# A change to a kernel

A Trainium2 kernel in Tile. Each change is traced through the code before it is run; then its result is given, and at the end why.

## The inputs

From the reference program:

~~~python
kernel_name = 'mk_decoder_preln_d1_seqx_r4_2e1123'
~~~

The reference program's inputs, by name, type and shape:

~~~text
x: float32 [32, 112, 256]
ctx_1024: float32 [32, 375, 256]
mask_BxSxS2_ik1: int32 [32, 112, 375]
L0_attn_norm1_w: float32 [256]
L0_attn_Wq: float32 [256, 256]
L0_attn_Wk: float32 [256, 256]
L0_attn_Wv: float32 [256, 256]
L0_attn_beta_w: float32 [256, 1]
L0_attn_beta_b: float32 [1]
L0_attn_Wo: float32 [256, 256]
L0_attn_alpha_logit: float32 [256]
L0_attn_norm2_w: float32 [256]
L0_attn_w_gate: float32 [256, 512]
L0_attn_w_up: float32 [256, 512]
L0_attn_w_down: float32 [512, 256]
L0_xattn_wq: float32 [256, 256]
L0_xattn_wk: float32 [256, 256]
L0_xattn_wv: float32 [256, 256]
L0_xattn_w_out: float32 [256, 256]
L0_ffn_gate_w: float32 [6, 256]
L0_ffn_gate_b: float32 [6]
L0_ffn_ew1: float32 [6, 256, 256]
L0_ffn_ew2: float32 [6, 256, 256]
L0_ffn_ew3: float32 [6, 256, 256]
L0_ffn_fc1: float32 [256, 256]
L0_ffn_fc2: float32 [256, 256]
L0_ffn_fc3: float32 [256, 256]
~~~

## The kernel

This version passes the check below. Parts that the changes do not touch are left out, as marked.

~~~python
from contextlib import ExitStack
import concourse.bass as bass
import concourse.tile as tile
from concourse import mybir
from concourse.masks import make_identity
from concourse._compat import with_exitstack
F32 = mybir.dt.float32
I32 = mybir.dt.int32
U32 = mybir.dt.uint32
AF = mybir.ActivationFunctionType
ALU = mybir.AluOpType
AX = mybir.AxisListType
PSUM = bass.MemoryType.PSUM
P = 128
GB = 4
NEG = -1.0e9
BIG = 3.0e38
@with_exitstack
def tile_decoder(ctx: ExitStack, tc: tile.TileContext, t: dict, out: bass.AP):
    nc = tc.nc
    x, ctxT, mask = t["x"], t["ctxT"], t["mask"]
    B, T, D = x.shape
    SK = ctxT.shape[2]
    H, HD = 16, 16
    NE = t["gate_wT"].shape[1]
    HID = t["w_gate"].shape[1]
    NC = D // P
    NT = GB * T
    KC = 3
    KP = SK // KC
    groups = B // GB
    SB = (groups - 1) * GB
    TM = P
    NTM = (2 * SB * T + NE * (TM - 1)) // TM
    NL = (SB * T + TM - 1) // TM
    CAP = NL * TM
    const = ctx.enter_context(tc.tile_pool(name="const", bufs=1))
    io = ctx.enter_context(tc.tile_pool(name="io", bufs=2))
    tok = ctx.enter_context(tc.tile_pool(name="tok", bufs=1))
    feat = ctx.enter_context(tc.tile_pool(name="feat", bufs=1))
    att = ctx.enter_context(tc.tile_pool(name="att", bufs=2))
    moe = ctx.enter_context(tc.tile_pool(name="moe", bufs=2))
    small = ctx.enter_context(tc.tile_pool(name="small", bufs=2))
    ps = ctx.enter_context(tc.tile_pool(name="ps", bufs=8, space=PSUM))
    dram = ctx.enter_context(tc.tile_pool(name="dram", bufs=1, space=bass.MemoryType.DRAM))
    early = ExitStack()
    dlt = early.enter_context(tc.tile_pool(name="dlt", bufs=1))
    lists = [dram.tile([NE * CAP, 1], F32, name=f"lists_{i}") for i in range(2 * GB)]
    rows = dram.tile([SB * T, D], F32, name="rows")
    results = dram.tile([2 * SB * T + NTM * TM, D], F32, name="results")
    kept = [dram.tile([GB, T, D], F32, name=f"kept_{g}") for g in range(groups - 1)]
    ctx.enter_context(tc.manual_schedule(engines={mybir.EngineType.PE}))
    spent = [0.0]
    def matmul(dst, lhsT, rhs, start=True, stop=True):
        n = 1
        for k in dst.shape[1:]:
            n *= k
        spent[0] += 2 * max(0.125, 0.017 + n / 1200)
        nc.tensor.matmul(dst, lhsT, rhs, start=start, stop=stop)
    def transpose(dst, src, one):
        spent[0] += 0.13
        nc.tensor.transpose(dst, src, one)
    def bank(name):
        return ps.tile([P, 512], F32, tag="bank", name=name)
    def load_x(g):
        xt = io.tile([T, GB, D], F32, tag="x", name=f"x_{g}", bufs=3)
        for b in range(1 if g else GB):
            some = slice(0, GB) if g else slice(b, b + 1)
            nc.sync.dma_start(out=xt[:, some], in_=x[g * GB : (g + 1) * GB][some].rearrange("b t d -> t b d"))
        return xt
    def load_ctx(b):
        cT = io.tile([P, NC, SK], F32, tag="cT", name=f"cT_{b}")
        nc.sync.dma_start(out=cT, in_=ctxT[b].rearrange("(c p) k -> p c k", p=P))
        mk = io.tile([T, SK], I32, tag="mk", name=f"mk_{b}")
        nc.sync.dma_start(out=mk, in_=mask[b])
        return cT, mk
    def weight(key):
        w = t[key]
        k, n = w.shape
        sb = const.tile([P, k // P, n], F32, tag=key, name=f"w_{key}")
        nc.sync.dma_start(out=sb, in_=w.rearrange("(c p) n -> p c n", p=P))
        return sb
    def expert_weights(e):
        for key, sb in (("ew1T", ew13[:, e, :, 0]), ("ew3T", ew13[:, e, :, 1]), ("ew2T", ew2[:, e])):
            nc.sync.dma_start(out=sb, in_=t[key][e].rearrange("(c p) n -> p c n", p=P))
    def per_feature(key):
        sb = const.tile([P, NC], F32, tag=key, name=f"v_{key}")
        nc.sync.dma_start(out=sb, in_=t[key].rearrange("(c p) -> p c", p=P))
        return sb
    x_next = load_x(0)
    n1 = per_feature("norm1_w")
    al = per_feature("alpha_logit")
    nbb = const.tile([T, 1], F32, tag="nbb", name="nbb")
    nc.sync.dma_start(out=nbb, in_=t["beta_b"].partition_broadcast(T))
    wk, wq, wv = weight("Wk"), weight("Wq"), weight("Wv")
    nwb = const.tile([T, D], F32, tag="nwb", name="nwb")
    wb = tok.tile([T, D], F32, tag="h", name="wb", bufs=3)
    nc.sync.dma_start(out=nwb, in_=t["beta_w"].rearrange("d o -> (d o)").partition_broadcast(T))
    nc.sync.dma_start(out=wb, in_=t["norm1_w"].partition_broadcast(T))
    nc.gpsimd.tensor_tensor(nwb, nwb, wb, ALU.mult)
    ctx_first = load_ctx(0)
    xwk, xwv = weight("xwkT"), weight("xwvT")
    n2 = per_feature("norm2_w")
    wo = weight("Wo")
    w_gate, w_up, w_down = weight("w_gate"), weight("w_up"), weight("w_down")
    xwq, xwo = weight("xwqT"), weight("xwoT")
    ctx_second = load_ctx(1)
    x_second = load_x(1)
    gb = const.tile([T, NE], F32, tag="gb", name="gb")
    nc.sync.dma_start(out=gb, in_=t["gate_b"].partition_broadcast(T))
    w_route = weight("gate_wT")
    fc1, fc2, fc3 = weight("fc1T"), weight("fc2T"), weight("fc3T")
    MI = t["ew1T"].shape[2]
    ident = const.tile([P, P], F32, tag="ident", name="ident")
    make_identity(nc, ident)
    causal = const.tile([T, T], F32, tag="causal", name="causal")
    nc.gpsimd.memset(causal, 1.0)
    nc.gpsimd.affine_select(
        out=causal, in_=causal, pattern=[[1, T]], compare_op=ALU.is_ge, fill=0.0, base=0, channel_multiplier=-1
    )
    sub = const.tile([P, P], F32, tag="sub", name="sub")
    nc.gpsimd.memset(sub, 0.0)
    first = sub.rearrange("p (n h) -> p n h", h=2)[:, :, 0]
    nc.gpsimd.affine_select(
        out=first, in_=first, pattern=[[-2, P // 2]], compare_op=ALU.not_equal, fill=1.0, base=-1, channel_multiplier=1
    )
    levels = []
    s = 2
    while s < T:
        n = P // (2 * s)
        lv = const.tile([P, P], F32, tag=f"lv{s}", name=f"lv{s}")
# ... lines 132 to 144 left out
    before = const.tile([T, NE, NE], F32, tag="before", name="before")
# ... lines 146 to 150 left out
    earlier = const.tile([T, T], F32, tag="earlier", name="earlier")
    nc.vector.tensor_tensor(earlier, causal, ident[:T, :T], ALU.subtract)
    ones = const.tile([T, P], F32, tag="ones", name="ones")
    nc.vector.memset(ones, 1.0)
    zeros = att.tile([TM, NE * NL], F32, tag="neg", name="zeros")
# ... lines 156 to 158 left out
    number = const.tile([T, 2, SB], F32, tag="number", name="number")
# ... lines 160 to 162 left out
    head = const.tile([P, NE], F32, tag="head", name="head")
    nc.gpsimd.iota(head, pattern=[[CAP, NE]], base=0, channel_multiplier=0, allow_small_or_imprecise_dtypes=True)
    free = const.tile([P, NE], F32, tag="free", name="free")
    nc.vector.tensor_copy(free, head)
    row_f = const.tile([T, 2, SB], F32, tag="row_f", name="row_f")
    row_i = const.tile([T, 2, SB], U32, tag="row_i", name="row_i")
    gate = const.tile([T, 2, SB], F32, tag="gate", name="gate")
    qscale = const.tile([P, 2], F32, tag="qscale", name="qscale")
    nc.vector.tensor_reduce(
        out=qscale, in_=ident.rearrange("p (j r k) -> p r j k", r=2, k=HD), axis=AX.XY, op=ALU.add
    )
    nc.vector.tensor_scalar_mul(qscale, qscale, 1.0 / HD**0.5)
    vxs = [const.tile([KP, KC, H // 2, 3, HD], F32, tag=f"vx{i}", name=f"vx{i}") for i in range(2)]
    for vx in vxs:
        nc.gpsimd.memset(vx[:, :, :, 1, :], 0.0)
    alpha = const.tile([P, NC], F32, tag="alpha", name="alpha")
    keep = const.tile([P, NC], F32, tag="keep", name="keep")
    nc.scalar.activation(alpha, al, AF.Exp, scale=-1.0)
    nc.vector.tensor_scalar_add(alpha, alpha, 1.0)
    nc.vector.reciprocal(alpha, alpha)
    nc.vector.tensor_scalar(keep, alpha, -1.0, 1.0, ALU.mult, ALU.add)
    nc.vector.tensor_scalar_mul(nbb, nbb, -1.0)
    def stat(tag, n=GB):
        return small.tile([T, n], F32, tag=tag, name=tag)
    def rsqrt_of(dst, v):
        n = v.shape[1]
        guess = stat("rs_i", n)
        nc.vector.tensor_scalar(guess.bitcast(I32), v.bitcast(I32), 1, None, ALU.logical_shift_right)
        nc.vector.tensor_scalar(guess.bitcast(I32), guess.bitcast(I32), -1.0, float(0x5F3759DF), ALU.mult, ALU.add)
        y, u = guess, stat("rs_u", n)
        for i in range(3):
            nc.vector.tensor_tensor(u, y, y, ALU.mult)
            nc.vector.scalar_tensor_tensor(u, u, -0.5, v, ALU.mult, ALU.mult)
            to = dst if i == 2 else guess
            nc.vector.scalar_tensor_tensor(to, u, 1.5, y, ALU.add, ALU.mult)
    def layernorm(dst, src, rms=None):
        st = small.tile([T, GB, 6], F32, tag="bst", name="bst")
        mv = small.tile([T, GB, 2], F32, tag="bmv", name="bmv")
        for b in range(GB):
            nc.vector.bn_stats(out=st[:, b, :], in_=src[:, b, :])
            nc.vector.bn_aggr(out=mv[:, b, :], in_=st[:, b, :])
        both = stat("both", 2 * GB)
        nc.vector.tensor_scalar_add(both[:, :GB], mv[:, :, 1], 1e-5)
        n = GB
        if rms is not None:
            nc.vector.scalar_tensor_tensor(both[:, GB:], both[:, :GB], 1e-6, mv[:, :, 1], ALU.mult, ALU.add)
            n = 2 * GB
        r = stat("rstd", 2 * GB)
        rsqrt_of(r[:, :n], both[:, :n])
        for b in range(GB):
            nc.vector.tensor_scalar(
                dst[:, b, :], src[:, b, :], mv[:, b, 0:1], r[:, b : b + 1], ALU.subtract, ALU.mult
            )
        if rms is not None:
            off = stat("off")
            nc.vector.scalar_tensor_tensor(off, mv[:, :, 0], -1.0, r[:, GB:], ALU.mult, ALU.mult)
            for b in range(GB):
                nc.scalar.activation(
                    rms[:, b, :], src[:, b, :], AF.Identity, bias=off[:, b : b + 1], scale=r[:, GB + b : GB + b + 1]
                )
    def to_features(src, scale=None):
        dst = feat.tile([P, NC, NT], F32, tag="nT", name="nT", bufs=3)
        for c in range(NC):
            pt = bank("pt")
            for b in range(GB):
                transpose(pt[:, b * T : (b + 1) * T], src[:, b, c * P : (c + 1) * P], ident[:T, :T])
            if c % 2 == 0:
                if scale is None:
                    nc.vector.tensor_copy(dst[:, c, :], pt[:, :NT])
                else:
                    nc.vector.tensor_scalar_mul(dst[:, c, :], pt[:, :NT], scale[:, c : c + 1])
            elif scale is None:
                nc.scalar.copy(dst[:, c, :], pt[:, :NT])
            else:
                nc.scalar.activation(dst[:, c, :], pt[:, :NT], AF.Copy, scale=scale[:, c : c + 1])
        return dst
    def project(dst, w, m, src):
        for c in range(NC):
            matmul(dst, w[:, c, m * P : (m + 1) * P], src[:, c, :], start=(c == 0), stop=(c == NC - 1))
    def back(dst, srcT, w, b):
        n = w.shape[1]
        for c in range(n):
            matmul(dst, srcT[:, c, b * T : (b + 1) * T], w[:, c, :], start=(c == 0), stop=(c == n - 1))
    def bcast(v, n):
        return v.unsqueeze(2).to_broadcast([v.shape[0], v.shape[1], n])
    def over_batches(m):
        return m.unsqueeze(1).to_broadcast([m.shape[0], GB, m.shape[1]])
    def delta_block(g, xt):
        a = dlt.tile([T, GB, D], F32, tag="a", name=f"a_{g}")
        h = tok.tile([T, GB, D], F32, tag="h", name=f"h_{g}", bufs=3)
        layernorm(a, xt, h)
        plain = nc.vector if g == 0 else nc.gpsimd
        hb = dlt.tile([T, GB, D], F32, tag="u", name=f"hb_{g}")
        plain.tensor_tensor(hb, h, over_batches(nwb), ALU.mult)
        beta = stat("beta")
        nc.vector.tensor_reduce(out=beta, in_=hb, axis=AX.X, op=ALU.add)
        nc.scalar.activation(beta, beta, AF.Exp, bias=nbb, scale=-1.0)
        nc.vector.tensor_scalar_add(beta, beta, 1.0)
        nc.vector.reciprocal(beta, beta)
        yield
        hT = to_features(h, n1)
        yield
        qk = dlt.tile([P, 2 * NC, NT], F32, tag="qk", name=f"qk_{g}")
        qT, kT = qk[:, :NC], qk[:, NC:]
        vE = dlt.tile([P, NC, NT], F32, tag="vo", name=f"vE_{g}")
# ... lines 268 to 277 left out
        for m in range(NC):
            pv = bank("pv")
            project(pv[:, :NT], wv, m, hT)
            vs = dlt.tile([P, NT], F32, tag="vs", name=f"vs_{g}_{m}")
# ... lines 282 to 288 left out
        G = dlt.tile([T, GB, T], F32, tag="G", name=f"G_{g}")
        A = dlt.tile([T, GB, T], F32, tag="A", name=f"A_{g}")
# ... lines 291 to 306 left out
            )
        sq = dlt.tile([T, GB, T], F32, tag="C", name=f"sq_{g}", bufs=2)
        plain.tensor_tensor(sq, G, over_batches(ident[:T, :T]), ALU.mult)
        ss = stat("ss")
        nc.vector.tensor_reduce(out=ss, in_=sq, axis=AX.X, op=ALU.add)
        nc.vector.tensor_scalar_max(ss, ss, 1e-24)
        br2 = stat("br2")
        nc.vector.reciprocal(br2, ss)
        nc.vector.tensor_tensor(br2, br2, beta, ALU.mult)
        br = stat("br")
        rsqrt_of(br, ss)
        nc.vector.tensor_tensor(br, br, beta, ALU.mult)
        X = dlt.tile([T, GB, T], F32, tag="X", name=f"X_{g}")
        W = dlt.tile([T, GB, T], F32, tag="W", name=f"W_{g}", bufs=2)
        plain.tensor_tensor(W, G, over_batches(sub[:T, :T]), ALU.mult)
        plain.tensor_tensor(W, W, bcast(br2, T), ALU.mult)
        plain.tensor_tensor(X, over_batches(ident[:T, :T]), W, ALU.subtract)
        yield
        yield
        def between_halves(i):
            C = dlt.tile([T, GB, T], F32, tag="C", name=f"C_{g}_{i}", bufs=2)
            nc.gpsimd.tensor_tensor(C, G, over_batches(levels[i][:T, :T]), ALU.mult)
            return C
        C = between_halves(0)
        for i in range(len(levels)):
            pw = bank("pw")
            for b in range(GB):
                matmul(pw[:T, b * T : (b + 1) * T], C[:, b, :], X[:, b, :], start=True, stop=True)
            W = dlt.tile([T, GB, T], F32, tag="W", name=f"W_{g}_{i}", bufs=2)
            nc.vector.tensor_tensor(W, pw[:T, :NT].rearrange("p (b t) -> p b t", b=GB), bcast(br2, T), ALU.mult)
# ... lines 337 to 339 left out
            Y = dlt.tile([T, GB, T], F32, tag="Y", name=f"Y_{g}_{i}")
            nc.scalar.copy(Y.rearrange("p b t -> p (b t)"), py[:T, :NT])
            yield
            if i < len(levels) - 1:
                px = bank("px")
                for b in range(GB):
                    matmul(px[:T, b * T : (b + 1) * T], Y[:, b, :], W[:, b, :], start=True, stop=True)
                Xf = X.rearrange("p b t -> p (b t)")
                nc.vector.tensor_tensor(Xf, Xf, px[:T, :NT], ALU.subtract)
                C = between_halves(i + 1)
# ... lines 350 to 356 left out
        V = tok.tile([T, GB, D], F32, tag="h", name=f"V_{g}", bufs=3)
        U = dlt.tile([T, GB, D], F32, tag="u", name=f"U_{g}")
# ... lines 359 to 378 left out
        oT = dlt.tile([P, NC, NT], F32, tag="vo", name=f"oT_{g}")
# ... lines 380 to 387 left out
        x1 = dlt.tile([T, GB, D], F32, tag="u", name=f"x1_{g}")
        for b2 in range(GB // 2):
# ... lines 390 to 393 left out
            nc.vector.tensor_tensor(
                x1[:, two, :], a[:, two, :], pw[:T].rearrange("p (b d) -> p b d", b=2), ALU.add
            )
        h2 = tok.tile([T, GB, D], F32, tag="h", name=f"h2_{g}", bufs=3)
        r2 = stat("r2")
        for b in range(GB):
            nc.scalar.activation(
                h2[:, b, :], x1[:, b, :], AF.Square, scale=1.0 / D**0.5, accum_out=r2[:, b : b + 1]
            )
        ms = stat("ms")
        nc.vector.tensor_scalar_add(ms, r2, 1e-6)
        rsqrt_of(r2, ms)
        for b in range(GB):
            nc.scalar.activation(h2[:, b, :], x1[:, b, :], AF.Copy, scale=r2[:, b : b + 1])
        yield
        yield
        yield
        h2T = to_features(h2, n2)
        yield
        gT = dlt.tile([P, HID // P, NT], F32, tag="qk", name=f"gT_{g}")
        for m in range(HID // P):
            gated(gT[:, m, :], w_gate, w_up, m, h2T)
            yield
        nc.gpsimd.tensor_tensor(xt, xt, x1, ALU.add)
        for b2 in range(GB // 2):
            pd = bank("pd")
            for i in range(2):
                back(pd[:T, i * D : (i + 1) * D], gT, w_down, 2 * b2 + i)
            two = slice(2 * b2, 2 * b2 + 2)
            nc.vector.tensor_tensor(
                xt[:, two, :], xt[:, two, :], pd[:T].rearrange("p (b d) -> p b d", b=2), ALU.add
            )
            yield
    def silu(dst, v):
        nc.scalar.activation(dst, v, AF.Tanh, scale=0.5)
        nc.vector.scalar_tensor_tensor(dst, dst, 1.0, v, ALU.add, ALU.mult)
    def gated(dst, w1, w3, m, aT):
        p1, p3 = bank("pg1"), bank("pg3")
        project(p1[:, :NT], w1, m, aT)
        project(p3[:, :NT], w3, m, aT)
        silu(dst, p1[:, :NT])
        nc.vector.scalar_tensor_tensor(dst, dst, 0.5, p3[:, :NT], ALU.mult, ALU.mult)
    def queries(g, xt):
        a2 = tok.tile([T, GB, D], F32, tag="h", name=f"a2_{g}", bufs=3)
        layernorm(a2, xt)
        yield
        yield
        aT = to_features(a2)
        yield
        qz_of[g] = qz = feat.tile([P, 2, NC, NT], F32, tag="qz", name=f"qz_{g}", bufs=2)
        for m in range(NC):
            pq = bank("pxq")
            project(pq[:, :NT], xwq, m, aT)
            nc.vector.tensor_scalar_mul(qz[:, 0, m, :], pq[:, :NT], qscale[:, 0:1])
            nc.scalar.activation(qz[:, 1, m, :], pq[:, :NT], AF.Copy, scale=qscale[:, 1:2])
        yield
    def keys_values(b):
        cT, mk = ctx_of.pop(b)
        neg = att.tile([T, SK], F32, tag="neg", name=f"neg_{b}")
        first = nc.vector.tensor_scalar(neg, mk, 1.0, NEG, ALU.is_equal, ALU.mult)
        if b < 2:
            tc.keep_in_program_order(first)
        flip = small.tile([T, 1], F32, tag="flip", name=f"flip_{b}")
        nc.vector.tensor_reduce(out=flip, in_=neg, axis=AX.X, op=ALU.max)
        nc.vector.tensor_scalar(flip, flip, -1.0, -1.0, ALU.is_gt, ALU.mult)
        kx = att.tile([P, NC, SK], F32, tag="kx", name=f"kx_{b}")
        vx = vxs[b % 2]
        kv_of[b] = (neg, flip), kx, vx
        for m in range(NC):
            pk = bank("pxk")
            project(pk[:, :SK], xwk, m, cT)
            nc.scalar.copy(kx[:, m, :], pk[:, :SK])
            yield
        for kc in range(KC):
            pv = bank("pxv")
            for c in range(NC):
                matmul(
                    pv[:KP, :D], cT[:, c, kc * KP : (kc + 1) * KP], xwv[:, c, :], start=(c == 0), stop=(c == NC - 1)
                )
            nc.vector.tensor_copy(
                vx[:, kc, :, 0::2, :], pv[:KP, :D].rearrange("p (h r d) -> p h r d", r=2, d=HD)
            )
            yield
    def scores(n):
        b, m, r = quads[n]
        if b not in sums_of:
            sums_of[b] = small.tile([T, H], F32, tag="sums", name=f"sums_{b}")
        (neg, flip), kx, _ = kv_of[b]
        qz = qz_of[b // GB]
        cols = slice((b % GB) * T, (b % GB + 1) * T)
        e = att.tile([T, 4, SK], F32, tag="e", name=f"e_{b}_{m}{r}", bufs=3)
        nmx = small.tile([T, 4], F32, tag="nmx", name="nmx")
        four = [bank("psc") for _ in range(4)]
        for j in range(4):
            rows = slice(32 * j, 32 * j + 32)
            nc.tensor.matmul(four[j][:T, :SK], qz[rows, r, m, cols], kx[rows, m, :], start=True, stop=True)
        for j in range(4):
            hd = 8 * m + 2 * j + r
            nc.vector.tensor_tensor_reduce(
                e[:, j, :], four[j][:T, :SK], neg, flip, BIG, ALU.add, ALU.min, nmx[:, j : j + 1]
            )
            nc.scalar.activation(
                e[:, j, :], e[:, j, :], AF.Exp, scale=-1.0, bias=nmx[:, j : j + 1],
                accum_out=sums_of[b][:, hd : hd + 1],
            )
        e_of[n] = e
    def turned(n):
        b, m, r = quads[n]
        e = e_of.pop(n)
        eT_of[n] = eT = att.tile([KP, KC, 4, T], F32, tag="eT", name=f"eT_{b}_{m}{r}")
        for kc in range(KC):
            pt = bank("pet")
            for j in range(4):
                nc.tensor.transpose(pt[:KP, j * T : (j + 1) * T], e[:, j, kc * KP : (kc + 1) * KP], ident[:T, :T])
            dst = eT[:, kc].rearrange("p j t -> p (j t)")
            nc.scalar.copy(dst, pt[:KP, :NT])
    def product(n):
        b, m, r = quads[n]
        eT, vx = eT_of.pop(n), kv_of[b][2]
        if b not in po_of:
            po = bank(f"po_{b}")
            po_of[b] = po[:, : NC * T].rearrange("p (m t) -> p m t", m=NC)
        for kc in range(KC):
            for j in range(4):
                pair_of = vx[:, kc, 4 * m + j].rearrange("p h d -> p (h d)")
                nc.tensor.matmul(
                    po_of[b][32 * j : 32 * j + 32, m, :],
                    pair_of[:, HD * r : HD * r + 32],
                    eT[:, kc, j, :],
                    start=(r == 0 and kc == 0),
                    stop=(r == 1 and kc == KC - 1),
                )
    def cross_out(b):
        xt, i = x_of[b // GB], b % GB
        rs = small.tile([T, H], F32, tag="rs", name="rs")
        nc.vector.reciprocal(rs, sums_of.pop(b))
        wide = io.tile([T, H, HD], F32, tag="mk", name=f"wide_{b}")
        nc.vector.tensor_copy(wide, bcast(rs, HD))
        of = wide.rearrange("p h d -> p (h d)")
        yield
        pt = bank("pot")
        for c in range(NC):
            transpose(pt[:, c * T : (c + 1) * T], of[:, c * P : (c + 1) * P], ident[:T, :T])
        rT = att.tile([P, NC, T], F32, tag="oTx", name=f"oTx_{b}", bufs=1)
        nc.scalar.copy(rT.rearrange("p c t -> p (c t)"), pt[:, : NC * T])
        nc.vector.tensor_tensor(rT, po_of.pop(b), rT, ALU.mult)
        yield
        pw = bank("pxo")
        back(pw[:T, :D], rT, xwo, 0)
        nc.vector.tensor_tensor(xt[:, i, :], xt[:, i, :], pw[:T, :D], ALU.add)
        yield
    def route(g, aT):
        pr = bank("pr")
        for b in range(GB):
            back(pr[:T, b * NE : (b + 1) * NE], aT, w_route, b)
        prob = small.tile([T, GB, NE], F32, tag="prob", name=f"prob_{g}")
        nc.vector.tensor_tensor(
            prob, pr[:T, : GB * NE].rearrange("p (b e) -> p b e", b=GB), over_batches(gb), ALU.add
        )
        nc.scalar.activation(prob, prob, AF.Exp, scale=-1.0)
        nc.vector.tensor_scalar_add(prob, prob, 1.0)
        nc.vector.reciprocal(prob, prob)
        shape = [T, GB, NE, NE]
        others = prob.unsqueeze(2).to_broadcast(shape)
        own = prob.unsqueeze(3).to_broadcast(shape)
        above = small.tile(shape, F32, tag="above", name=f"above_{g}", bufs=1)
        same = small.tile(shape, F32, tag="same", name=f"same_{g}", bufs=1)
        nc.vector.tensor_tensor(above, others, own, ALU.is_gt)
        nc.vector.tensor_tensor(same, others, own, ALU.is_equal)
        nc.vector.tensor_tensor(same, same, before.unsqueeze(1).to_broadcast(shape), ALU.mult)
        nc.vector.tensor_tensor(above, above, same, ALU.add)
        place = small.tile([T, GB, NE], F32, tag="place", name=f"place_{g}")
        nc.vector.tensor_reduce(out=place, in_=above, axis=AX.X, op=ALU.add)
        ge = small.tile([T, GB, NE], F32, tag="ge", name=f"ge_{g}")
        nc.vector.scalar_tensor_tensor(ge, place, 1.5, prob, ALU.is_lt, ALU.mult)
        ws = stat("ws")
        nc.vector.tensor_reduce(out=ws, in_=ge, axis=AX.X, op=ALU.add)
        nc.vector.tensor_scalar_add(ws, ws, 1e-8)
        nc.vector.reciprocal(ws, ws)
        nc.vector.tensor_tensor(ge, ge, bcast(ws, NE), ALU.mult)
        return place, ge
    def dispatch(g, a3, place, ge):
# ... lines 576 to 579 left out
        pick = small.tile([T, 2, GB, NE], F32, tag="pick", name=f"pick_{g}", bufs=1)
        work = small.tile([T, 2, GB, NE], F32, tag="work", name=f"work_{g}", bufs=1)
        taken = small.tile([T, GB, NE], F32, tag="taken", name=f"taken_{g}", bufs=1)
# ... lines 583 to 593 left out
        rank = small.tile([T, GB, NE], F32, tag="rank", name=f"rank_{g}", bufs=1)
# ... lines 595 to 608 left out
    def ffn(g, e, aT, w1, w3, w2, emit):
        n = w2.shape[1]
        hT = moe.tile([P, n, NT], F32, tag="hT", name=f"hT_{g}_{e}")
        for m in range(n):
            gated(hT[:, m, :], w1, w3, m, aT)
            yield
        for b2 in range(GB // 2):
            pd = bank("pe2")
            for i in range(2):
                back(pd[:T, i * D : (i + 1) * D], hT, w2, 2 * b2 + i)
            emit(b2, pd)
            yield
    def shared(g, acc, aT, first=lambda: None):
        def emit(b2, pd):
            two = slice(2 * b2, 2 * b2 + 2)
            nc.vector.tensor_tensor(
                acc[:, two, :], acc[:, two, :], pd[:T].rearrange("p (b d) -> p b d", b=2), ALU.add
            )
        for i, _ in enumerate(ffn(g, NE, aT, fc1, fc2, fc3, emit)):
            yield
            if i == 0:
                first()
                yield
    def store(g, acc):
        nc.sync.dma_start(out=out[g * GB : (g + 1) * GB].rearrange("b t d -> t b d"), in_=acc)
    def normed(g, acc):
        a3 = tok.tile([T, GB, D], F32, tag="h", name=f"a3_{g}", bufs=3)
        layernorm(a3, acc)
        return a3
    def mixture_sparse(g, acc):
        a3 = normed(g, acc)
        yield
        aT = to_features(a3)
        yield
        places = dispatch(g, a3, *route(g, aT))
        next(places)
        yield
        yield from shared(g, acc, aT, lambda: next(places, None))
        nc.sync.dma_start(out=kept[g].rearrange("b t d -> t b d"), in_=acc)
    def mixture_dense(g, acc):
        a3 = normed(g, acc)
        yield
        aT = to_features(a3)
        _, ge = route(g, aT)
        for e in range(NE):
            def emit(b2, pd):
                for i in range(2):
                    b = 2 * b2 + i
                    nc.vector.scalar_tensor_tensor(
                        acc[:, b, :], pd[:T, i * D : (i + 1) * D], ge[:, b, e : e + 1], acc[:, b, :],
                        ALU.mult, ALU.add,
                    )
            yield from ffn(g, e, aT, ew13[:, e, :, 0], ew13[:, e, :, 1], ew2[:, e], emit)
        yield from shared(g, acc, aT)
    def tables():
        def tab(name, shape, dt=F32):
            return late.tile(shape, dt, tag=name, name=name)
        gathers = []
        at = tab("at", [1, NTM])
        nc.gpsimd.iota(at, pattern=[[1, NTM]], base=0, channel_multiplier=0, allow_small_or_imprecise_dtypes=True)
        line = tab("line", [NTM, 1])
        nc.gpsimd.iota(line, pattern=[[0, 1]], base=0, channel_multiplier=1, allow_small_or_imprecise_dtypes=True)
# ... lines 671 to 674 left out
        more = att.tile([P, NE, NL], F32, tag="e", name="more", bufs=3)
# ... lines 676 to 678 left out
        tiles = tab("tiles", [P, NE])
# ... lines 680 to 698 left out
        over = att.tile(shape, F32, tag="e", name="over", bufs=3)
# ... lines 700 to 708 left out
        for i, table in enumerate(lists):
            part = late.tile([NTM, TM], F32, tag=("xg", "xg", "xg", "xg", "xT", "xT", "hs", "hs")[i],
# ... lines 711 to 742 left out
        for _ in range(4):
# ... lines 744 to 746 left out
    def gather(i, take):
        xg = late.tile([TM, D], F32, tag="xg", name=f"xg_{i}", bufs=4)
        nc.gpsimd.indirect_dma_start(
            out=xg, out_offset=None, in_=rows[:],
            in_offset=bass.IndirectOffsetOnAxis(ap=take[:, i : i + 1], axis=0),
        )
        return xg
    def sparse_tiles(take, put, which, xgs):
        w13 = ew13.rearrange("p e c j n -> p (e c j n)")
        w2 = ew2.rearrange("p e c n -> p (e c n)")
        CH = MI // P
        xTs, hs, hTs, at, scatters = {}, {}, {}, {}, []
        def turn(src, tag, pool, name, n, on_act):
            pt = bank(name)
            for c in range(n):
                transpose(pt[:, c * TM : (c + 1) * TM], src[:, c * P : (c + 1) * P], ident)
            dst = pool.tile([P, n, TM], F32, tag=tag, name=name, bufs=2)
            if on_act:
                nc.scalar.copy(dst.rearrange("p c t -> p (c t)"), pt[:, : n * TM])
            else:
                nc.vector.tensor_copy(dst.rearrange("p c t -> p (c t)"), pt[:, : n * TM])
            return dst
        def up(i):
# ... lines 770 to 779 left out
            h = late.tile([TM, MI], F32, tag="hs", name=f"hs_{i}", bufs=3)
# ... lines 781 to 783 left out
        def down(i):
# ... lines 785 to 790 left out
            y = late.tile([TM, D], F32, tag="y", name=f"y_{i}", bufs=3)
# ... lines 792 to 811 left out
    def combine():
        homes = [(io, "x", 3), (att, "e", 3), (att, "eT", 2), (feat, "qz", 2)] * 2 + [(tok, "h", 3)]
        def ask(g):
            three = []
            for i in range(3):
                pool, tag, bufs = homes[(3 * g + i) % len(homes)]
                h = pool.tile([T, GB, D], F32, tag=tag, name=f"back_{g}_{i}", bufs=bufs)
                if i == 0:
                    src = kept[g].rearrange("b t d -> t b d")
                else:
                    at = ((i - 1) * SB + g * GB) * T
                    src = results[at : at + GB * T].rearrange("(b t) d -> t b d", t=T)
                nc.sync.dma_start(out=h, in_=src)
                three.append(h)
            return three
        asked = [ask(0), ask(1)]
        for g in range(groups - 1):
            if g + 2 < groups - 1:
                asked.append(ask(g + 2))
            xk, *ys = asked[g]
            yield
            for b in range(GB):
                i = g * GB + b
                for c in range(2):
                    nc.vector.scalar_tensor_tensor(
                        xk[:, b], ys[c][:, b], gate[:, c, i : i + 1], xk[:, b], ALU.mult, ALU.add
                    )
                yield
            store(g, xk)
    quads = [(b, m, r) for b in range(B) for m in range(NC) for r in range(2)]
    per = len(quads) // groups
    each = per // GB
    x_of, ctx_of = {0: x_next, 1: x_second}, {0: ctx_first, 1: ctx_second}
    qz_of, kv_of, sums_of, e_of, eT_of, po_of = {}, {}, {}, {}, {}, {}
    def chained(*parts):
        for part in parts:
            yield from part
    def drain(stream):
        for _ in stream:
            pass
    costs = []
    def metered(stream):
        before = spent[0]
        for _ in stream:
            costs.append(spent[0] - before)
            yield
            before = spent[0]
    def ahead(g):
        yield from delta_block(g, x_of[g])
        yield from queries(g, x_of[g])
    early_kv = chained(keys_values(0), keys_values(1))
    for i, _ in enumerate(metered(ahead(0))):
        for _ in range({5: 2, 8: 1, 10: 1, 12: 1, 14: 1, 16: 1, 22: 2, 33: 1}.get(i, 0)):
            next(early_kv, None)
    drain(early_kv)
    def loads():
        for e in range(NE):
            expert_weights(e)
            yield
    idle = [cost < 0.3 for cost in costs]
    costs = [max(cost, 1.4) for cost in costs]
    four_out, mixed = 4 * 5 * 1.1, 9 * 1.7
    main, others, out_of, kv = ahead(1), iter(()), iter(()), iter(())
    at = 0
    for n in range(len(quads) + 2):
        g, i = divmod(n, per)
        b, q = divmod(n, each)
        last = g >= groups - 1
        if i == 0:
            gone = 0.0
        if i == 0 and 0 < g < groups:
            drain(main)
            others = mixture_sparse(g - 1, x_of[g - 1])
            if g < groups - 1:
                main, at = following, 1
            else:
                early.close()
                late = ctx.enter_context(tc.tile_pool(name="late", bufs=1))
                ew13 = late.tile([P, NE, NC, 2, MI], F32, tag="ew13", name="ew13")
                ew2 = late.tile([P, NE, MI // P, D], F32, tag="ew2", name="ew2")
                tiles = tables()
                main = loads()
        side, mains, pauses = [], [], 0
        if q == 1:
            if b + 2 < B:
                ctx_of[b + 2] = load_ctx(b + 2)
            if b + 1 < B and b + 1 not in kv_of:
                kv = keys_values(b + 1)
        if b > 0:
            side += [kv] * (0, 2, 2, 1)[q]
        if last:
            mains.append(main)
            side += [others] * ((0, 0, 0, 1, 1, 1, 2, 1, 1, 1, 1, 0, 0, 0, 0, 0)[i] if g < groups else 0)
            side += [tiles] * ((0, 0, 0, 0, 0, 0, 0, 1, 1, 1, 0, 1, 4, 4, 4, 4)[i] if g < groups else 3)
        else:
            if g > 0 and i in (3, 4, 5, 7, 8, 9, 10, 11, 12):
                side.append(others)
            if i == 13 and g + 2 < groups:
                x_of[g + 2] = load_x(g + 2)
                following = ahead(g + 2)
            whole = sum(costs) + (four_out + mixed if g else 0.75 * four_out)
            want = whole * (i + 1) / per - sum(1.1 if x is kv else 1.7 for x in side) - gone
            gone += sum(1.1 if x is kv else 1.7 for x in side)
            while at < len(costs) and len(mains) < 3 and (want > costs[at] / 2 or not mains):
                if idle[at]:
                    pauses += 1
                mains.append(main)
                want -= costs[at]
                gone += costs[at]
                at += 1
        if q == 1 and b > 0:
            out_of = cross_out(b - 1)
            next(out_of)
        if n > 1:
            turned(n - 2)
        def filler(first):
            for pile in (first, mains if first is side else side):
                if pile:
                    next(pile.pop(0), None)
                    return
        asked, until = n >= len(quads), spent[0]
        if mains and (pauses or last):
            next(mains.pop(0), None)
            filler(side)
        else:
            filler(mains)
        if spent[0] == until and not asked:
            scores(n)
            asked = True
        if n > 1:
            product(n - 2)
        filler(side if len(side) >= len(mains) else mains)
        if not asked:
            scores(n)
        if q == 2:
            drain(out_of)
        while mains or side:
            for pile in (side, mains):
                if pile:
                    next(pile.pop(0), None)
        if q == 1:
            next(out_of, None)
        if i == per - 1 and g + 2 < groups:
            drain(main)
            next(following)
    for _ in range(2):
        next(tiles)
    drain(out_of)
    dense = mixture_dense(groups - 1, x_of[groups - 1])
    next(dense)
    drain(tiles)
    rest = combine()
    next(rest)
    for _ in dense:
        next(rest, None)
    store(groups - 1, x_of[groups - 1])
    drain(rest)
def _layout(inputs):
    import numpy as np
    a = {k: np.asarray(v) for k, v in inputs.items()}
    swap = lambda v: np.ascontiguousarray(np.swapaxes(v, -1, -2))
    return {
        "x": a["x"],
        "ctxT": swap(a["ctx_1024"]),
# ... lines 976 to 1001 left out
def kernel(**inputs):
# ... lines 1003 to 1007 left out
    for name, v in _layout(inputs).items():
        v = np.ascontiguousarray(v)
        arrays[f"in_{name}_dram"] = v
        args[name] = nc.dram_tensor(f"in_{name}_dram", v.shape, mybir.dt.from_np(v.dtype), kind="ExternalInput").ap()
    out = nc.dram_tensor("out_0_dram", args["x"].shape, F32, kind="ExternalOutput").ap()
# ... lines 1013 to 1017 left out
~~~

## The check

Each version is built for the chip and then run in the instruction-level simulator with its race detector on. The run must end, and the outputs must be finite and agree with the reference within bounds. A version can fail by a data race, a semaphore race, a deadlock, NaN or inf, wrong values, a read of memory that it has not written, or a refusal by the build. The simulator fills memory that was never written with NaN and refuses most reads of bytes that still belong to an earlier tile. Tile gives a tile its slot at its first write; tiles of one tag take their slots in the order in which the code first writes them, while other ready work may be reordered; a deadlock over slots is found when the kernel is built.

## Change 1, to the kernel above

~~~diff
--- before.py
+++ after.py
@@ -68,12 +68,14 @@
             some = slice(0, GB) if g else slice(b, b + 1)
             nc.sync.dma_start(out=xt[:, some], in_=x[g * GB : (g + 1) * GB][some].rearrange("b t d -> t b d"))
         return xt
-    def load_ctx(b):
+    def load_keys(b):
         cT = io.tile([P, NC, SK], F32, tag="cT", name=f"cT_{b}")
         nc.sync.dma_start(out=cT, in_=ctxT[b].rearrange("(c p) k -> p c k", p=P))
+        return cT
+    def load_mask(b):
         mk = io.tile([T, SK], I32, tag="mk", name=f"mk_{b}")
         nc.sync.dma_start(out=mk, in_=mask[b])
-        return cT, mk
+        return mk
     def weight(key):
         w = t[key]
         k, n = w.shape
@@ -92,19 +94,20 @@
     al = per_feature("alpha_logit")
     nbb = const.tile([T, 1], F32, tag="nbb", name="nbb")
     nc.sync.dma_start(out=nbb, in_=t["beta_b"].partition_broadcast(T))
+    xwk = weight("xwkT")
+    keys_first = load_keys(0)
+    xwv = weight("xwvT")
     wk, wq, wv = weight("Wk"), weight("Wq"), weight("Wv")
     nwb = const.tile([T, D], F32, tag="nwb", name="nwb")
     wb = tok.tile([T, D], F32, tag="h", name="wb", bufs=3)
     nc.sync.dma_start(out=nwb, in_=t["beta_w"].rearrange("d o -> (d o)").partition_broadcast(T))
     nc.sync.dma_start(out=wb, in_=t["norm1_w"].partition_broadcast(T))
     nc.gpsimd.tensor_tensor(nwb, nwb, wb, ALU.mult)
-    ctx_first = load_ctx(0)
-    xwk, xwv = weight("xwkT"), weight("xwvT")
+    mask_first, keys_second, mask_second = load_mask(0), load_keys(1), load_mask(1)
     n2 = per_feature("norm2_w")
     wo = weight("Wo")
     w_gate, w_up, w_down = weight("w_gate"), weight("w_up"), weight("w_down")
     xwq, xwo = weight("xwqT"), weight("xwoT")
-    ctx_second = load_ctx(1)
     x_second = load_x(1)
     gb = const.tile([T, NE], F32, tag="gb", name="gb")
     nc.sync.dma_start(out=gb, in_=t["gate_b"].partition_broadcast(T))
@@ -182,6 +185,7 @@
     nc.vector.reciprocal(alpha, alpha)
     nc.vector.tensor_scalar(keep, alpha, -1.0, 1.0, ALU.mult, ALU.add)
     nc.vector.tensor_scalar_mul(nbb, nbb, -1.0)
+    ctx.enter_context(tc.manual_schedule(engines={mybir.EngineType.DVE, mybir.EngineType.Activation}))
     def stat(tag, n=GB):
         return small.tile([T, n], F32, tag=tag, name=tag)
     def rsqrt_of(dst, v):
@@ -201,6 +205,8 @@
         for b in range(GB):
             nc.vector.bn_stats(out=st[:, b, :], in_=src[:, b, :])
             nc.vector.bn_aggr(out=mv[:, b, :], in_=st[:, b, :])
+            if b == GB // 2 - 1:
+                yield
         both = stat("both", 2 * GB)
         nc.vector.tensor_scalar_add(both[:, :GB], mv[:, :, 1], 1e-5)
         n = GB
@@ -209,6 +215,7 @@
             n = 2 * GB
         r = stat("rstd", 2 * GB)
         rsqrt_of(r[:, :n], both[:, :n])
+        yield
         for b in range(GB):
             nc.vector.tensor_scalar(
                 dst[:, b, :], src[:, b, :], mv[:, b, 0:1], r[:, b : b + 1], ALU.subtract, ALU.mult
@@ -250,10 +257,11 @@
     def delta_block(g, xt):
         a = dlt.tile([T, GB, D], F32, tag="a", name=f"a_{g}")
         h = tok.tile([T, GB, D], F32, tag="h", name=f"h_{g}", bufs=3)
-        layernorm(a, xt, h)
+        yield from layernorm(a, xt, h)
         plain = nc.vector if g == 0 else nc.gpsimd
         hb = dlt.tile([T, GB, D], F32, tag="u", name=f"hb_{g}")
         plain.tensor_tensor(hb, h, over_batches(nwb), ALU.mult)
+        yield
         beta = stat("beta")
         nc.vector.tensor_reduce(out=beta, in_=hb, axis=AX.X, op=ALU.add)
         nc.scalar.activation(beta, beta, AF.Exp, bias=nbb, scale=-1.0)
@@ -307,21 +315,22 @@
             )
         sq = dlt.tile([T, GB, T], F32, tag="C", name=f"sq_{g}", bufs=2)
         plain.tensor_tensor(sq, G, over_batches(ident[:T, :T]), ALU.mult)
+        yield
         ss = stat("ss")
         nc.vector.tensor_reduce(out=ss, in_=sq, axis=AX.X, op=ALU.add)
         nc.vector.tensor_scalar_max(ss, ss, 1e-24)
         br2 = stat("br2")
         nc.vector.reciprocal(br2, ss)
         nc.vector.tensor_tensor(br2, br2, beta, ALU.mult)
-        br = stat("br")
-        rsqrt_of(br, ss)
-        nc.vector.tensor_tensor(br, br, beta, ALU.mult)
         X = dlt.tile([T, GB, T], F32, tag="X", name=f"X_{g}")
         W = dlt.tile([T, GB, T], F32, tag="W", name=f"W_{g}", bufs=2)
         plain.tensor_tensor(W, G, over_batches(sub[:T, :T]), ALU.mult)
         plain.tensor_tensor(W, W, bcast(br2, T), ALU.mult)
         plain.tensor_tensor(X, over_batches(ident[:T, :T]), W, ALU.subtract)
         yield
+        br = stat("br")
+        rsqrt_of(br, ss)
+        nc.vector.tensor_tensor(br, br, beta, ALU.mult)
         yield
         def between_halves(i):
             C = dlt.tile([T, GB, T], F32, tag="C", name=f"C_{g}_{i}", bufs=2)
@@ -405,6 +414,7 @@
         rsqrt_of(r2, ms)
         for b in range(GB):
             nc.scalar.activation(h2[:, b, :], x1[:, b, :], AF.Copy, scale=r2[:, b : b + 1])
+        nc.gpsimd.tensor_tensor(xt, xt, x1, ALU.add)
         yield
         yield
         yield
@@ -414,7 +424,6 @@
         for m in range(HID // P):
             gated(gT[:, m, :], w_gate, w_up, m, h2T)
             yield
-        nc.gpsimd.tensor_tensor(xt, xt, x1, ALU.add)
         for b2 in range(GB // 2):
             pd = bank("pd")
             for i in range(2):
@@ -435,7 +444,7 @@
         nc.vector.scalar_tensor_tensor(dst, dst, 0.5, p3[:, :NT], ALU.mult, ALU.mult)
     def queries(g, xt):
         a2 = tok.tile([T, GB, D], F32, tag="h", name=f"a2_{g}", bufs=3)
-        layernorm(a2, xt)
+        yield from layernorm(a2, xt)
         yield
         yield
         aT = to_features(a2)
@@ -448,17 +457,9 @@
             nc.scalar.activation(qz[:, 1, m, :], pq[:, :NT], AF.Copy, scale=qscale[:, 1:2])
         yield
     def keys_values(b):
-        cT, mk = ctx_of.pop(b)
-        neg = att.tile([T, SK], F32, tag="neg", name=f"neg_{b}")
-        first = nc.vector.tensor_scalar(neg, mk, 1.0, NEG, ALU.is_equal, ALU.mult)
-        if b < 2:
-            tc.keep_in_program_order(first)
-        flip = small.tile([T, 1], F32, tag="flip", name=f"flip_{b}")
-        nc.vector.tensor_reduce(out=flip, in_=neg, axis=AX.X, op=ALU.max)
-        nc.vector.tensor_scalar(flip, flip, -1.0, -1.0, ALU.is_gt, ALU.mult)
+        cT = keys_of.pop(b)
         kx = att.tile([P, NC, SK], F32, tag="kx", name=f"kx_{b}")
         vx = vxs[b % 2]
-        kv_of[b] = (neg, flip), kx, vx
         for m in range(NC):
             pk = bank("pxk")
             project(pk[:, :SK], xwk, m, cT)
@@ -473,7 +474,15 @@
             nc.vector.tensor_copy(
                 vx[:, kc, :, 0::2, :], pv[:KP, :D].rearrange("p (h r d) -> p h r d", r=2, d=HD)
             )
-            yield
+            if kc < KC - 1:
+                yield
+        neg = att.tile([T, SK], F32, tag="neg", name=f"neg_{b}")
+        nc.vector.tensor_scalar(neg, mask_of.pop(b), 1.0, NEG, ALU.is_equal, ALU.mult)
+        flip = small.tile([T, 1], F32, tag="flip", name=f"flip_{b}")
+        nc.vector.tensor_reduce(out=flip, in_=neg, axis=AX.X, op=ALU.max)
+        nc.vector.tensor_scalar(flip, flip, -1.0, -1.0, ALU.is_gt, ALU.mult)
+        kv_of[b] = (neg, flip), kx, vx
+        yield
     def scores(n):
         b, m, r = quads[n]
         if b not in sums_of:
@@ -487,7 +496,10 @@
         for j in range(4):
             rows = slice(32 * j, 32 * j + 32)
             nc.tensor.matmul(four[j][:T, :SK], qz[rows, r, m, cols], kx[rows, m, :], start=True, stop=True)
+        e_of[n] = e
         for j in range(4):
+            if j == 2:
+                yield
             hd = 8 * m + 2 * j + r
             nc.vector.tensor_tensor_reduce(
                 e[:, j, :], four[j][:T, :SK], neg, flip, BIG, ALU.add, ALU.min, nmx[:, j : j + 1]
@@ -496,7 +508,6 @@
                 e[:, j, :], e[:, j, :], AF.Exp, scale=-1.0, bias=nmx[:, j : j + 1],
                 accum_out=sums_of[b][:, hd : hd + 1],
             )
-        e_of[n] = e
     def turned(n):
         b, m, r = quads[n]
         e = e_of.pop(n)
@@ -631,12 +642,9 @@
                 yield
     def store(g, acc):
         nc.sync.dma_start(out=out[g * GB : (g + 1) * GB].rearrange("b t d -> t b d"), in_=acc)
-    def normed(g, acc):
+    def mixture_sparse(g, acc):
         a3 = tok.tile([T, GB, D], F32, tag="h", name=f"a3_{g}", bufs=3)
-        layernorm(a3, acc)
-        return a3
-    def mixture_sparse(g, acc):
-        a3 = normed(g, acc)
+        yield from layernorm(a3, acc)
         yield
         aT = to_features(a3)
         yield
@@ -646,7 +654,8 @@
         yield from shared(g, acc, aT, lambda: next(places, None))
         nc.sync.dma_start(out=kept[g].rearrange("b t d -> t b d"), in_=acc)
     def mixture_dense(g, acc):
-        a3 = normed(g, acc)
+        a3 = tok.tile([T, GB, D], F32, tag="h", name=f"a3_{g}", bufs=3)
+        yield from layernorm(a3, acc)
         yield
         aT = to_features(a3)
         _, ge = route(g, aT)
@@ -841,7 +850,7 @@
     quads = [(b, m, r) for b in range(B) for m in range(NC) for r in range(2)]
     per = len(quads) // groups
     each = per // GB
-    x_of, ctx_of = {0: x_next, 1: x_second}, {0: ctx_first, 1: ctx_second}
+    x_of, keys_of, mask_of = {0: x_next, 1: x_second}, {0: keys_first, 1: keys_second}, {0: mask_first, 1: mask_second}
     qz_of, kv_of, sums_of, e_of, eT_of, po_of = {}, {}, {}, {}, {}, {}
     def chained(*parts):
         for part in parts:
@@ -861,7 +870,7 @@
         yield from queries(g, x_of[g])
     early_kv = chained(keys_values(0), keys_values(1))
     for i, _ in enumerate(metered(ahead(0))):
-        for _ in range({5: 2, 8: 1, 10: 1, 12: 1, 14: 1, 16: 1, 22: 2, 33: 1}.get(i, 0)):
+        for _ in range({2: 4, 4: 1, 9: 2, 26: 2, 37: 1}.get(i, 0)):
             next(early_kv, None)
     drain(early_kv)
     def loads():
@@ -869,8 +878,8 @@
             expert_weights(e)
             yield
     idle = [cost < 0.3 for cost in costs]
-    costs = [max(cost, 1.4) for cost in costs]
-    four_out, mixed = 4 * 5 * 1.1, 9 * 1.7
+    costs = [0.7 if cost < 0.3 else max(cost, 1.4) for cost in costs]
+    four_out, mixed = 4 * 5 * 1.1, 10 * 1.7
     main, others, out_of, kv = ahead(1), iter(()), iter(()), iter(())
     at = 0
     for n in range(len(quads) + 2):
@@ -891,30 +900,31 @@
                 ew2 = late.tile([P, NE, MI // P, D], F32, tag="ew2", name="ew2")
                 tiles = tables()
                 main = loads()
-        side, mains, pauses = [], [], 0
+        side, mains, busy = [], [], 0
         if q == 1:
             if b + 2 < B:
-                ctx_of[b + 2] = load_ctx(b + 2)
-            if b + 1 < B and b + 1 not in kv_of:
+                keys_of[b + 2] = load_keys(b + 2)
+            if b + 1 < B and b > 0:
                 kv = keys_values(b + 1)
+        if q == 3 and b + 2 < B:
+            mask_of[b + 2] = load_mask(b + 2)
         if b > 0:
             side += [kv] * (0, 2, 2, 1)[q]
         if last:
             mains.append(main)
-            side += [others] * ((0, 0, 0, 1, 1, 1, 2, 1, 1, 1, 1, 0, 0, 0, 0, 0)[i] if g < groups else 0)
+            side += [others] * ((0, 0, 1, 2, 1, 1, 2, 1, 1, 1, 1, 0, 0, 0, 0, 0)[i] if g < groups else 0)
             side += [tiles] * ((0, 0, 0, 0, 0, 0, 0, 1, 1, 1, 0, 1, 4, 4, 4, 4)[i] if g < groups else 3)
         else:
-            if g > 0 and i in (3, 4, 5, 7, 8, 9, 10, 11, 12):
-                side.append(others)
+            if g > 0:
+                side += [others] * (0, 0, 1, 2, 1, 1, 0, 1, 1, 1, 1, 1, 1, 0, 0, 0)[i]
             if i == 13 and g + 2 < groups:
                 x_of[g + 2] = load_x(g + 2)
                 following = ahead(g + 2)
             whole = sum(costs) + (four_out + mixed if g else 0.75 * four_out)
             want = whole * (i + 1) / per - sum(1.1 if x is kv else 1.7 for x in side) - gone
             gone += sum(1.1 if x is kv else 1.7 for x in side)
-            while at < len(costs) and len(mains) < 3 and (want > costs[at] / 2 or not mains):
-                if idle[at]:
-                    pauses += 1
+            while at < len(costs) and busy < 3 and (want > costs[at] / 2 or not mains):
+                busy += not idle[at]
                 mains.append(main)
                 want -= costs[at]
                 gone += costs[at]
@@ -922,33 +932,27 @@
         if q == 1 and b > 0:
             out_of = cross_out(b - 1)
             next(out_of)
+        turn = [0]
+        def filler():
+            was = spent[0]
+            while spent[0] == was and (mains or side):
+                pile = (mains, side)[turn[0] % 2] or mains or side
+                next(pile.pop(0), None)
+                if spent[0] != was:
+                    turn[0] += 1
         if n > 1:
             turned(n - 2)
-        def filler(first):
-            for pile in (first, mains if first is side else side):
-                if pile:
-                    next(pile.pop(0), None)
-                    return
-        asked, until = n >= len(quads), spent[0]
-        if mains and (pauses or last):
-            next(mains.pop(0), None)
-            filler(side)
-        else:
-            filler(mains)
-        if spent[0] == until and not asked:
-            scores(n)
-            asked = True
+        filler()
         if n > 1:
             product(n - 2)
-        filler(side if len(side) >= len(mains) else mains)
-        if not asked:
-            scores(n)
+        soft = scores(n) if n < len(quads) else iter(())
+        next(soft, None)
+        filler()
+        drain(soft)
         if q == 2:
             drain(out_of)
         while mains or side:
-            for pile in (side, mains):
-                if pile:
-                    next(pile.pop(0), None)
+            filler()
         if q == 1:
             next(out_of, None)
         if i == per - 1 and g + 2 < groups:
@@ -958,7 +962,8 @@
         next(tiles)
     drain(out_of)
     dense = mixture_dense(groups - 1, x_of[groups - 1])
-    next(dense)
+    for _ in range(3):
+        next(dense)
     drain(tiles)
     rest = combine()
     next(rest)
~~~

### Trace

1. Hunks in order.
 - `load_ctx` splits into `load_keys` (io tag `cT`, 2 slots) and `load_mask` (io tag `mk`, 2 slots).
 - Startup DMAs are reordered.
 - A second `manual_schedule` covers DVE and Activation.
 - `layernorm` becomes a generator with two yields; its callers use `yield from`.
 - `delta_block` gets yields after `hb` and `sq`; `br` moves one yield later; `xt += x1` moves up.
 - `keys_values` computes `neg`/`flip` and sets `kv_of[b]` last.
 - `scores` becomes a generator that pauses at `j == 2`.
 - `normed` is inlined.
 - The early key steps, `others` counts, cost figures, `filler` and the `dense` start change.

2. Generators left unconsumed? A plain `layernorm(...)` call would now do nothing. The callers are `delta_block`, `queries`, `mixture_sparse` and `mixture_dense`, and all four use `yield from`. `scores(n)` has one call site: `next(soft, None)` runs it to `j == 2`, then `drain(soft)` finishes it. `e_of[n] = e` is set before the pause; `turned` pops it two iterations later. Every half is emitted.

3. `kv_of[b]` before its first reader. `keys_values` yields twice over m, twice for kc = 0, 1, and once after `flip`: 5 steps, with `kv_of` set in the fifth. Startup gives 4+1+2+2+1 = 10 steps for batches 0 and 1, then `drain(early_kv)`. For b = 1, `side += [kv] * (0, 2, 2, 1)[q]` gives 2+2+1 = 5, so `kv_of[2]` is set at q = 3, and `scores` for batch 2 starts one iteration later. At b = 0 no new kv is made (`b > 0`), and batch 1 is already done. At b = B-1 and beyond, the exhausted generator is met by `next(..., None)`.

4. Masks and the `mk` slots, shared with `wide`. `mask_of[b + 2]` is loaded at (b, q=3) and popped at (b+1, q=3), one batch later. First writes run mk_0, mk_1, mk_2 at (0,3), wide_0 at (1,1), mk_3 at (1,3). When wide_0 is written only mk_2 is pending, since mk_0 and mk_1 were read at startup. When mk_3 is written, mk_2 still awaits its reader, but wide_0 had its last read in the `pot` transposes at the end of (1,1). At (2,1) wide_1 meets mk_3 alone, because mk_2 was read at (1,3). Two slots suffice on each trip. For `cT`, cT_{b+2} at (b,1) coexists with cT_{b+1}, cT_b having been consumed.

5. Could `vxs[b % 2]` be overwritten under `product`? `keys_values(b+1)` shares its vx with batch b-1. That batch's last quad is multiplied at (b, q=1). The two kv steps of q = 1 write only `kx`; vx writes start at q = 2. In code order the readers precede, and Tile orders the WAR. `kx_{b+1}` replaces kx_{b-1}, last read by scores at (b-1, 3).

6. Does `others` at i = 2 read `x_of[g-1]` too early? `cross_out` for that group's last batch adds into `xt[:, 3, :]` only at `if q == 2: drain(out_of)`, which follows both fillers of that iteration. The first `layernorm` segment stops at `if b == GB // 2 - 1: yield`, having read batches 0 and 1 only. Just one call is given at i = 2; batches 2 and 3 are read at i = 3, after the drain. The placement holds.

7. Number of `others` calls. Previously 9 calls carried the stream through to its `kept[g]` DMA. Two added yields make 11. The new tuple sums to 1+2+1+1+1+1+1+1+1+1 = 11, ending at i = 12, before `load_x(g + 2)` at 13 needs a third `x` slot. In the last group 1+2+1+1+2+1+1+1+1 = 11. The second `next(places)` falls in call 7, at i = 6, before `tiles` starts at i = 7. The body of `dispatch` is left out. `mixture_dense` gets three `next` calls for its first three yields, after `drain(out_of)`.

8. Program order on DVE and Activation: can a first write wait on a release that lies later in the code? `bst`, `bmv` and `rstd` now live across yields. At most the main stream and `others` (or `dense`) are in a layernorm at once, which is two tiles for two slots. `rs_i`, `rs_u` and `both` are finished inside a segment. `ss` and `br2` exist only in the main stream. For tag `h`, main holds one of h, V, h2, a2 with a brief handover and `others` holds a3: at most three. For `e`, `turned(n-2)` precedes `scores(n)`, so e_{n-1} and e_n occupy two of three; `more` and `over` sit in partly unseen `tables`, so their exact spans are not claimed.

9. PSUM with the split `scores`. During the mid-filler, `po` and psc 2, 3 are held: their DVE reads come after the filler's DVE work. Banks psc 0, 1 were read before it. That leaves 5 of 8 banks; `to_features` uses 2, `gated` 2, and the visible delta segments 1 or 2 at a time. `po_{b-1}` is read at the end of q = 1 and `po_b` opens at q = 2. No visible segment demands a sixth bank; `sparse_tiles` is partly hidden.

10. The remaining moves. `xt += x1` stays after the writes of x1 and after `a`'s layernorm of xt. Nothing visible reads xt between the two places, and the DVE `pd` additions still follow. Both operands are SBUF, legal for GpSimd: the Trainium skill's PSUM page bars that engine only from PSUM. `br` reads `ss` and `beta`, still live, and is computed before the level loop. Moving `hb`'s reduce behind a yield keeps tag `u` (one slot) until that reduce, and U is later in the same stream.

11. `filler` ends: each pass pops from a nonempty list, with `pile = ... or mains or side`, and the outer `while mains or side` empties both. `turn` in the main loop does not touch the local `turn` of `sparse_tiles`. Main is drained before the next group's scores, so `qz_of[g]` exists. The tile-step counts before `next(tiles)` are unchanged.

12. Nested `manual_schedule` contexts: the Trainium skill does not say how they combine, and no printed line shows a refusal. The orders above are consistent with code order on PE, DVE and Activation together.

13. Forecast: a pass. The riskiest new access is the early layernorm read of `x_of[g-1]` at i = 2, closed by the half split `if b == GB // 2 - 1: yield`. The main residue is a slot deadlock through left-out lines now that DVE and Activation are held in order.

Verdict before the run: it passes the check (chance of passing: 82 in 100).

### Result

The version passed the check. It also gave the right result on a Trainium2 chip.

## Why change 1 passed

A near version deadlocked:

~~~text
DeadlockException: Deadlock detected!
Tile x_3_3427 (needed by I-3428, InstDMACopy from kernel.py::69) is waiting for a slot of tag 'x' of pool 'io' (bufs=3); all of that tag's slots are held by x_0_103, x_1_151, x_2_1853.
Tile cT_4_1547 (needed by I-1548, InstDMACopy from kernel.py::73) is waiting for a slot of tag 'cT' of pool 'io' (bufs=2); all of that tag's slots are held by cT_2_848, cT_3_1167.
Tile wide_0_1173 (needed by I-1174, InstTensorCopy from kernel.py::545) is waiting for a slot of tag 'mk' of pool 'io' (bufs=2); all of that tag's slots are held by mk_2_850, mk_3_1169.
[cut]
~~~

From that version to this one:

~~~diff
--- before.py
+++ after.py
@@ -77,6 +77,4 @@
         nc.sync.dma_start(out=mk, in_=mask[b])
         return mk
-    def load_ctx(b):
-        return load_keys(b), load_mask(b)
     def weight(key):
         w = t[key]
@@ -98,5 +96,5 @@
     nc.sync.dma_start(out=nbb, in_=t["beta_b"].partition_broadcast(T))
     xwk = weight("xwkT")
-    ctx_first = load_keys(0)
+    keys_first = load_keys(0)
     xwv = weight("xwvT")
     wk, wq, wv = weight("Wk"), weight("Wq"), weight("Wv")
@@ -106,6 +104,5 @@
     nc.sync.dma_start(out=wb, in_=t["norm1_w"].partition_broadcast(T))
     nc.gpsimd.tensor_tensor(nwb, nwb, wb, ALU.mult)
-    ctx_first = ctx_first, load_mask(0)
-    ctx_second = load_ctx(1)
+    mask_first, keys_second, mask_second = load_mask(0), load_keys(1), load_mask(1)
     n2 = per_feature("norm2_w")
     wo = weight("Wo")
@@ -461,5 +458,5 @@
         yield
     def keys_values(b):
-        cT, mk = ctx_of[b]
+        cT = keys_of.pop(b)
         kx = att.tile([P, NC, SK], F32, tag="kx", name=f"kx_{b}")
         vx = vxs[b % 2]
@@ -481,5 +478,5 @@
                 yield
         neg = att.tile([T, SK], F32, tag="neg", name=f"neg_{b}")
-        nc.vector.tensor_scalar(neg, mk, 1.0, NEG, ALU.is_equal, ALU.mult)
+        nc.vector.tensor_scalar(neg, mask_of.pop(b), 1.0, NEG, ALU.is_equal, ALU.mult)
         flip = small.tile([T, 1], F32, tag="flip", name=f"flip_{b}")
         nc.vector.tensor_reduce(out=flip, in_=neg, axis=AX.X, op=ALU.max)
@@ -854,5 +851,5 @@
     per = len(quads) // groups
     each = per // GB
-    x_of, ctx_of = {0: x_next, 1: x_second}, {0: ctx_first, 1: ctx_second}
+    x_of, keys_of, mask_of = {0: x_next, 1: x_second}, {0: keys_first, 1: keys_second}, {0: mask_first, 1: mask_second}
     qz_of, kv_of, sums_of, e_of, eT_of, po_of = {}, {}, {}, {}, {}, {}
     def chained(*parts):
@@ -907,7 +904,9 @@
         if q == 1:
             if b + 2 < B:
-                ctx_of[b + 2] = load_ctx(b + 2)
+                keys_of[b + 2] = load_keys(b + 2)
             if b + 1 < B and b > 0:
                 kv = keys_values(b + 1)
+        if q == 3 and b + 2 < B:
+            mask_of[b + 2] = load_mask(b + 2)
         if b > 0:
             side += [kv] * (0, 2, 2, 1)[q]
~~~

The place where the near version broke is pool tag `mk` of `io`, whose two slots serve the masks and also `wide`. The added `manual_schedule` line keeps DVE in program order, and Tile gives slots at first writes, in code order. So whatever frees a slot for `wide_0` must not come after it on DVE.

`if q == 3 and b + 2 < B:` with `mask_of[b + 2] = load_mask(b + 2)` satisfies this. `mk_2` is loaded at (b, q) = (0,3). `wide_0` takes the other slot at (1,1) and has its last read in the `pot` transposes there. `mk_3` follows at (1,3), and `mk_2` is read by `neg` in that same iteration.

The near version called `load_ctx(b + 2)` at `q == 1`, before `next(out_of)`. At (1,1) that put `mk_3` beside the still unread `mk_2`. The message says so: `wide_0_1173` waits, with the slots held by `mk_2_850` and `mk_3_1169`. The DVE read that frees `mk_2` was emitted at (1,3), behind `wide_0`'s own DVE copy. The waits on `x_3_3427` and `cT_4_1547` are likely downstream.

The starting kernel also loaded the mask at `q == 1`. There only PE was scheduled by hand, so DVE could read `mk_2` ahead of `wide_0`.

The slot rule comes from the task's check, the held slots from the message, and the DVE order from the code.

The trace in hindsight. Step 4 decided it: it listed the first writes of tag `mk` as mk_2, wide_0, mk_3, wide_1 and found a free slot at each. Step 8 supplied the program order on DVE that makes this list binding. The recounts hold: five steps per `keys_values`, ten at startup, eleven `others` calls in both tuples, call 7 at i = 6 in the last group, and five free banks during the middle filler. 

The build and the run settle step 12's doubt about two `manual_schedule` contexts, and step 13's about a slot deadlock through left-out lines. Steps 7, 8 and 9 rested partly on unseen `dispatch`, `tables` and `sparse_tiles`. Step 4 never asked what loading the mask at `q == 1` would have done; the near version shows that.

To carry over. When a change puts an engine into program order, list for each tag shared by different tiles the first writes and last reads in code order, and check that no first write on that engine needs a slot freed by a later read on the same engine.
